# Reordering of work across the scalar, vector and tensor queues in the software-pipelined image-and-text fusion layer

A Trainium2 kernel in raw Bass, reviewed for correctness before it was run.

## The reference

~~~python
import numpy as np
import jax
import jax.numpy as jnp
def _softmax(x, axis=-1):
    return jax.nn.softmax(x, axis=axis)
def _gelu(x):
    return jax.nn.gelu(x, approximate=True)
def _silu(x):
    return jax.nn.silu(x)
def _sigmoid(x):
    return jax.nn.sigmoid(x)
def _layernorm(x, axis=-1, eps=1e-05):
    m = jnp.mean(x, axis=axis, keepdims=True)
    v = jnp.var(x, axis=axis, keepdims=True)
    return (x - m) / jnp.sqrt(v + eps)
def _scatter_add(tgt, idx, src, axis=0):
    return tgt.at[idx].add(src)
def _segment_sum(src, seg, n):
    return jax.ops.segment_sum(src, seg, n)
kernel_name = 'mk_early_fusion_d1_tok_img1024_r4_79979d'
def setup_inputs(seed: int=0):
    np.random.seed(seed)
    _w = jnp.asarray
    def _rec_inputs():
        import jax
        import jax.numpy as jnp
        _rk = jax.random.key(seed)
        x = -0.00016672 + 0.999947 * jax.random.normal(jax.random.fold_in(_rk, 1), (16, 3, 96, 96), jnp.float32)
        txt = -6.04713e-11 + 0.999984 * jax.random.normal(jax.random.fold_in(_rk, 2), (16, 77, 256), jnp.float32)
        return (x, txt)
    x, txt = _rec_inputs()
    def _L0_tok_setup():
        import jax, jax.numpy as jnp
        import numpy as np
        PATCH = 16
        EPS = 1e-05
        def _patchify(x, p):
            B, C, H, W = x.shape
            hp, wp = (H // p, W // p)
            x = x.reshape(B, C, hp, p, wp, p)
            x = x.transpose(0, 2, 4, 1, 3, 5)
            return x.reshape(B, hp * wp, C * p * p)
        key = jax.random.key(seed)
        ks = jax.random.split(key, 6)
        B, C, H = (64, 3, 96)
        E = 256
        P = PATCH
        N = (H // P) ** 2
        D = C * P * P
        x = jax.random.normal(ks[0], (B, C, H, H), dtype=jnp.float32)
        W = jax.random.normal(ks[1], (D, E), dtype=jnp.float32) * (1.0 / np.sqrt(D))
        b = jnp.zeros((E,), dtype=jnp.float32)
        cls_token = jax.random.normal(ks[2], (1, 1, E), dtype=jnp.float32) * 0.02
        pos_embedding = jax.random.normal(ks[3], (1, N + 1, E), dtype=jnp.float32) * 0.02
        gamma = jnp.ones((E,), dtype=jnp.float32)
        beta = jnp.zeros((E,), dtype=jnp.float32)
        return {'x': x, 'W': W, 'b': b, 'cls_token': cls_token, 'pos_embedding': pos_embedding, 'gamma': gamma, 'beta': beta}
    _L0_tok_all = _L0_tok_setup()
    _L0_tok_in = {k: v for k, v in _L0_tok_all.items() if k in ('W', 'b', 'cls_token', 'pos_embedding', 'gamma', 'beta')}
    del _L0_tok_all
    def _L0_attn_setup():
        import jax, jax.numpy as jnp
        import numpy as np
        from math import sqrt
        N_HEAD = 16
        W_SCALE = 0.02
        def _reference_tuple_inner(x, W_dq, W_uq, W_dkv, W_uk, W_uv, W_o):
            B, T, C = x.shape
            nh = N_HEAD
            hs = C // nh
            n_kvl = W_dkv.shape[0]
            k_eff = (W_dq.T @ W_uq.T @ W_uk).reshape(nh, hs, n_kvl)
            v_eff = jnp.transpose((W_uv.T @ W_o.T).reshape(n_kvl, nh, hs), (1, 0, 2))
            c_kv = x @ W_dkv.T
            q = x @ W_dq.T @ W_uq.T
            q = q.reshape(B, T, nh, hs)
            q_lat = jnp.einsum('bqhd,hdl->bhql', q, k_eff)
            attn = jnp.einsum('bhql,bkl->bhqk', q_lat, c_kv) / sqrt(hs)
            causal = jnp.tril(jnp.ones((T, T), dtype=bool))
            attn = jnp.where(causal[None, None], attn, -jnp.inf)
            attn = jax.nn.softmax(attn, axis=-1)
            y_lat = jnp.einsum('bhqk,bkl->bhql', attn, c_kv)
            y = jnp.einsum('bhql,hld->bqhd', y_lat, v_eff).reshape(B, T, C)
            return (y, c_kv)
        key = jax.random.key(seed)
        ks = jax.random.split(key, 7)
        B, T, C = (2, 512, 256)
        QL, KVL = (128, 128)
        return {'x': jax.random.normal(ks[0], (B, T, C), dtype=jnp.float32), 'W_dq': jax.random.normal(ks[1], (QL, C), dtype=jnp.float32) * W_SCALE, 'W_uq': jax.random.normal(ks[2], (C, QL), dtype=jnp.float32) * W_SCALE, 'W_dkv': jax.random.normal(ks[3], (KVL, C), dtype=jnp.float32) * W_SCALE, 'W_uk': jax.random.normal(ks[4], (C, KVL), dtype=jnp.float32) * W_SCALE, 'W_uv': jax.random.normal(ks[5], (C, KVL), dtype=jnp.float32) * W_SCALE, 'W_o': jax.random.normal(ks[6], (C, C), dtype=jnp.float32) * W_SCALE}
    _L0_attn_all = _L0_attn_setup()
    _L0_attn_in = {k: v for k, v in _L0_attn_all.items() if k in ('W_dq', 'W_uq', 'W_dkv', 'W_uk', 'W_uv', 'W_o')}
    del _L0_attn_all
    def _L0_ffn_setup():
        import jax, jax.numpy as jnp
        import numpy as np
        HIDDEN = 256
        INNER = 1024
        def _weight_quant(w):
            scale = 1.0 / jnp.clip(jnp.mean(jnp.abs(w)), 1e-05)
            wq = jnp.clip(jnp.round(w * scale), -1.0, 1.0) / scale
            return w + jax.lax.stop_gradient(wq - w)
        def _act_quant(x):
            scale = 127.0 / jnp.clip(jnp.max(jnp.abs(x), axis=-1, keepdims=True), 1e-05)
            xq = jnp.clip(jnp.round(x * scale), -128.0, 127.0) / scale
            return x + jax.lax.stop_gradient(xq - x)
        def _bitlinear(x, w):
            return jnp.einsum('bsi,oi->bso', _act_quant(x), _weight_quant(w))
        key = jax.random.key(seed)
        k0, k1, k2, k3 = jax.random.split(key, 4)
        x = jax.random.normal(k0, (4, 512, HIDDEN), dtype=jnp.float32)
        w_gate = jax.random.normal(k1, (INNER, HIDDEN), dtype=jnp.float32) / np.sqrt(HIDDEN)
        w_up = jax.random.normal(k2, (INNER, HIDDEN), dtype=jnp.float32) / np.sqrt(HIDDEN)
        w_down = jax.random.normal(k3, (HIDDEN, INNER), dtype=jnp.float32) / np.sqrt(INNER)
        return {'x': x, 'w_gate': w_gate, 'w_up': w_up, 'w_down': w_down}
    _L0_ffn_all = _L0_ffn_setup()
    _L0_ffn_in = {k: v for k, v in _L0_ffn_all.items() if k in ('w_gate', 'w_up', 'w_down')}
    del _L0_ffn_all
    return {'x': x, 'txt': txt, 'L0_tok_W': _L0_tok_in['W'], 'L0_tok_b': _L0_tok_in['b'], 'L0_tok_cls_token': _L0_tok_in['cls_token'], 'L0_tok_pos_embedding': _L0_tok_in['pos_embedding'], 'L0_tok_gamma': _L0_tok_in['gamma'], 'L0_tok_beta': _L0_tok_in['beta'], 'L0_attn_W_dq': _L0_attn_in['W_dq'], 'L0_attn_W_uq': _L0_attn_in['W_uq'], 'L0_attn_W_dkv': _L0_attn_in['W_dkv'], 'L0_attn_W_uk': _L0_attn_in['W_uk'], 'L0_attn_W_uv': _L0_attn_in['W_uv'], 'L0_attn_W_o': _L0_attn_in['W_o'], 'L0_ffn_w_gate': _L0_ffn_in['w_gate'], 'L0_ffn_w_up': _L0_ffn_in['w_up'], 'L0_ffn_w_down': _L0_ffn_in['w_down']}
def reference(x, txt, L0_tok_W, L0_tok_b, L0_tok_cls_token, L0_tok_pos_embedding, L0_tok_gamma, L0_tok_beta, L0_attn_W_dq, L0_attn_W_uq, L0_attn_W_dkv, L0_attn_W_uk, L0_attn_W_uv, L0_attn_W_o, L0_ffn_w_gate, L0_ffn_w_up, L0_ffn_w_down):
    import jax
    import jax.numpy as jnp
    def _L0_tok_ref(x, W, b, cls_token, pos_embedding, gamma, beta):
        import jax, jax.numpy as jnp
        import numpy as np
        PATCH = 16
        EPS = 1e-05
        def _patchify(x, p):
            B, C, H, W = x.shape
            hp, wp = (H // p, W // p)
            x = x.reshape(B, C, hp, p, wp, p)
            x = x.transpose(0, 2, 4, 1, 3, 5)
            return x.reshape(B, hp * wp, C * p * p)
        B = x.shape[0]
        patches = _patchify(x, PATCH)
        tok = jnp.einsum('bnd,de->bne', patches, W) + b
        cls = jnp.broadcast_to(cls_token, (B, 1, tok.shape[-1]))
        h = jnp.concatenate([cls, tok], axis=1) + pos_embedding
        mu = jnp.mean(h, axis=-1, keepdims=True)
        var = jnp.mean(jnp.square(h - mu), axis=-1, keepdims=True)
        out = (h - mu) * jax.lax.rsqrt(var + EPS) * gamma + beta
        return out
    def _L0_attn_ref(x, W_dq, W_uq, W_dkv, W_uk, W_uv, W_o):
        import jax, jax.numpy as jnp
        import numpy as np
        from math import sqrt
        N_HEAD = 16
        W_SCALE = 0.02
        def _reference_tuple_inner(x, W_dq, W_uq, W_dkv, W_uk, W_uv, W_o):
            B, T, C = x.shape
            nh = N_HEAD
            hs = C // nh
            n_kvl = W_dkv.shape[0]
            k_eff = (W_dq.T @ W_uq.T @ W_uk).reshape(nh, hs, n_kvl)
            v_eff = jnp.transpose((W_uv.T @ W_o.T).reshape(n_kvl, nh, hs), (1, 0, 2))
            c_kv = x @ W_dkv.T
            q = x @ W_dq.T @ W_uq.T
            q = q.reshape(B, T, nh, hs)
            q_lat = jnp.einsum('bqhd,hdl->bhql', q, k_eff)
            attn = jnp.einsum('bhql,bkl->bhqk', q_lat, c_kv) / sqrt(hs)
            causal = jnp.tril(jnp.ones((T, T), dtype=bool))
            attn = jnp.where(causal[None, None], attn, -jnp.inf)
            attn = jax.nn.softmax(attn, axis=-1)
            y_lat = jnp.einsum('bhqk,bkl->bhql', attn, c_kv)
            y = jnp.einsum('bhql,hld->bqhd', y_lat, v_eff).reshape(B, T, C)
            return (y, c_kv)
        return _reference_tuple_inner(x, W_dq, W_uq, W_dkv, W_uk, W_uv, W_o)[0]
    def _L0_ffn_ref(x, w_gate, w_up, w_down):
        import jax, jax.numpy as jnp
        import numpy as np
        HIDDEN = 256
        INNER = 1024
        def _weight_quant(w):
            scale = 1.0 / jnp.clip(jnp.mean(jnp.abs(w)), 1e-05)
            wq = jnp.clip(jnp.round(w * scale), -1.0, 1.0) / scale
            return w + jax.lax.stop_gradient(wq - w)
        def _act_quant(x):
            scale = 127.0 / jnp.clip(jnp.max(jnp.abs(x), axis=-1, keepdims=True), 1e-05)
            xq = jnp.clip(jnp.round(x * scale), -128.0, 127.0) / scale
            return x + jax.lax.stop_gradient(xq - x)
        def _bitlinear(x, w):
            return jnp.einsum('bsi,oi->bso', _act_quant(x), _weight_quant(w))
        gate = jax.nn.silu(_bitlinear(x, w_gate))
        up = _bitlinear(x, w_up)
        return _bitlinear(gate * up, w_down)
    h = _L0_tok_ref(x, L0_tok_W, L0_tok_b, L0_tok_cls_token, L0_tok_pos_embedding, L0_tok_gamma, L0_tok_beta)
    h = jnp.concatenate([h, txt], axis=1)
    h = h + _L0_attn_ref(_layernorm(h, axis=-1), L0_attn_W_dq, L0_attn_W_uq, L0_attn_W_dkv, L0_attn_W_uk, L0_attn_W_uv, L0_attn_W_o)
    h = h + _L0_ffn_ref(_layernorm(h, axis=-1), L0_ffn_w_gate, L0_ffn_w_up, L0_ffn_w_down)
    return h
_drawn_inputs = setup_inputs
def setup_inputs(seed=0):
    import zlib
    import numpy as np
    out = dict(_drawn_inputs(seed))
    spreads = {'L0_tok_b': (0.0, 0.1), 'L0_tok_gamma': (1.0, 0.2), 'L0_tok_beta': (0.0, 0.1)}
    factors = {'L0_attn_W_dq': 8.0,
     'L0_attn_W_uq': 8.0,
     'L0_attn_W_dkv': 8.0,
     'L0_attn_W_uk': 8.0,
     'L0_attn_W_uv': 8.0,
     'L0_attn_W_o': 8.0,
     'L0_ffn_w_gate': 4.345,
     'L0_ffn_w_up': 4.194,
     'L0_ffn_w_down': 4.189}
    for name, (base, spread) in spreads.items():
        noise = np.random.default_rng([zlib.crc32(name.encode()), seed]).standard_normal(out[name].shape)
        drawn = base * np.exp(spread * noise) if base else spread * noise
        out[name] = jnp.asarray(drawn.astype(out[name].dtype))
    for name, factor in factors.items():
        out[name] = (out[name] * factor).astype(out[name].dtype)
    return out
~~~

## The kernel before

This version passed the check below.

Parts that the change does not touch are left out, as marked.

~~~python
from contextlib import ExitStack
import concourse.bass as bass
from concourse import mybir
F32 = mybir.dt.float32
BF16 = mybir.dt.bfloat16
ALU = mybir.AluOpType
ACT = mybir.ActivationFunctionType
AX_X = mybir.AxisListType.X
P = 128
BATCH = 16
PAIRS = BATCH // 2
PATCH = 16
SIDE = 6
NPATCH = SIDE * SIDE
IMG = NPATCH + 1
TXT = 77
T = IMG + TXT
E = 256
EK = E // P
PK = 3 * PATCH * PATCH // P
B_AT = 64
ROWS = B_AT + IMG
HEADS = 16
HS = E // HEADS
LAT = 128
BANKS = 4
HPB = HEADS // BANKS
PARTS = 3
COPIES = 8
SHIFT = P - T
INNER = 1024
IK = INNER // P
HALF = INNER // 2
EPS = 1e-5
TINY = 1e-5
QMAX = 127.0
MAGIC = 1.5 * 2.0 ** 23
NEG = -1e30
def fusion_kernel(nc, patches, txt, tok_w, tok_b, cls, pos, gamma, beta, w_dq, w_uqT, w_dkv, w_uk,
                  w_uv, w_oT, w_gateT, w_upT, w_downT, identity, masks, out):
    with ExitStack() as ctx:
        def sb(name, shape, dt=F32):
            return ctx.enter_context(nc.sbuf_tensor(name, shape, dt))
        def psum(name, shape):
            return ctx.enter_context(nc.psum_tensor(name, shape, F32))
        def sem(name):
            return ctx.enter_context(nc.semaphore(name))
# ... lines 48 to 51 left out
        maxmask = sb("maxmask", [P, 2, HPB, T], BF16)
        w_emb = sb("w_emb", [P, PK, E])
        tokbias = sb("tokbias", [P, E])
        posrow = sb("posrow", [P, E])
# ... lines 56 to 79 left out
        h = sb("h", [P, BATCH, E])
        pat = sb("pat", [P, PK, ROWS])
        emb = sb("emb", [P, E])
        embn = sb("embn", [P, E])
# ... lines 84 to 210 left out
        N_CONST, N_TOK, N_ROW, N_ATTN, N_FFN, N_TXT = 80, 16, 96, 96, 48, 48
        ZERO_ROWS = 2
# ... lines 213 to 254 left out
        def _(pool):
# ... lines 256 to 262 left out
            pool.wait_ge(set_pool, 5)
            def embed(i):
                pool.wait_ge(s_emv, i + 1)
                pool.tensor_tensor(e_ve[0:ROWS], e_mv[0:ROWS, 1:2], eps_t[0:ROWS, 0:1], ALU.add).then_inc(s_eve, 1)
# ... lines 267 to 283 left out
            def ln2(i, x):
# ... lines 285 to 287 left out
                pool.tensor_tensor(f_rs[0:T], f_ve[0:T], nhalf[0:T, 0:1], ALU.pow).then_inc(s_frs, 1)
            def iteration(i, last=False):
                part_c(i, 0)
                part_c(i, 1)
                if i is not 0:
                    ln2(i - 1, 1)
                if not last:
                    embed(i + 1)
                    ln1(i + 1)
                ln2(i, 0)
            embed(0)
            ln1(0)
            iteration(0)
            with pool.Fori(1, PAIRS - 1) as i:
                iteration(i)
            iteration(PAIRS - 1, last=True)
            ln2(PAIRS - 1, 1)
        @block.scalar
        def _(act):
# ... lines 307 to 324 left out
            act.wait_ge(wq_ps, 1)
            act.activation(w_qkv[:, :, 0:E], G_ps[:].rearrange("p (k e) -> p k e", k=EK), ACT.Copy,
                           scale=HS ** -0.5).then_inc(wq_sb, 1)
            act.copy(wqT[:].rearrange("p k e -> p (k e)"), U_ps[:]).then_inc(wq_sb, 1)
            act.wait_ge(keff_ps, 1)
            act.copy(kv_eff[:], G_ps[:]).then_inc(keff_sb, 1)
            act.wait_ge(wkv_ps, 1)
            act.copy(w_qkv[:, 0, E:3 * E], U_ps[:]).then_inc(wkv_sb, 1)
            act.wait_ge(wkv_ps, 2)
            act.copy(w_qkv[:, 1, E:3 * E], G_ps[:]).then_inc(wkv_sb, 1)
            def evac_xnT(i):
                act.wait_ge(s_xnT_ps, i + 1)
                act.copy(xnT[:].rearrange("p k t -> p (k t)"), M0[:, 0:EK * 2 * T]).then_inc(s_xnT, 1)
            def part_a(i, x):
                act.wait_ge(s_qk_ps, i * 2 + x + 1)
                q = M1[0:T].rearrange("p (s h o d) -> p s h o d", s=2, h=HEADS, o=1)
                act.copy(stk[0:T, x, 0, :, 0:3], q[:, 0].broadcast_to([T, HEADS, 3, HS])).then_inc(s_parta, 1)
                act.copy(stk[0:T, x, 1, :, 0:7:3], q[:, 1].broadcast_to([T, HEADS, 3, HS])).then_inc(s_parta, 1)
            def part_b(i, x):
                act.wait_ge(s_rest, i * 2 + x + 1)
                r = rest[0:T, x].rearrange("p (s h o d) -> p s h o d", s=2, h=HEADS, o=1)
                act.copy(stk[0:T, x, 0, :, 3:6], r[:, 0].broadcast_to([T, HEADS, 3, HS])).then_inc(s_partb, 1)
                act.copy(stk[0:T, x, 1, :, 1:8:3], r[:, 1].broadcast_to([T, HEADS, 3, HS])).then_inc(s_partb, 1)
            def evac_stack(i, x):
                for n in range(4):
                    act.wait_ge(s_stk_ps, (i * 2 + x) * 4 + n + 1)
                    act.copy(stT[:, n % 2, n // 2, 0:8 * T], St_ps[:, n, 0:8 * T]).then_inc(s_stk, 1)
            def evac_max(i, x):
                act.wait_ge(s_nmT_ps, i * 2 + x + 1)
                act.copy(maxmask[0:BANKS * PARTS, x].rearrange("p c t -> p (c t)"),
                         M1_h[0:BANKS * PARTS, 0:HPB * T]).then_inc(s_nmT, 1)
            def evac_v(i):
                act.wait_ge(s_v_ps, i + 1)
                act.copy(vone[0:T, :, :, 0:HS],
                         M0[0:T].rearrange("p (x h d) -> p x h d", x=2, h=HEADS)).then_inc(s_v, 1)
            def exp(i, x):
                for n in range(2):
                    act.wait_ge(s_st_ps, (i * 2 + x) * 2 + n + 1)
                    if not (i is 0 and x == 0):
                        act.wait_ge(s_y_ps, i * 2 + x)
                    act.activation(prob[0:T, 2 * n:2 * n + 2].rearrange("p g c t -> p g (c t)"),
                                   S_ps[0:T, 2 * n:2 * n + 2, 0:4 * T], ACT.Exp).then_inc(s_prob, 1)
            def tanh(i, x, n):
                act.wait_ge(s_gu_ps, (i * 2 + x) * 2 + n + 1)
                act.activation(th[0:T, n], G_ps[0:T], ACT.Tanh, scale=xs[0:T, 2:3]).then_inc(s_th, 1)
            def evac_hT(i, x):
                act.wait_ge(s_hT_ps, i * 2 + x + 1)
                act.copy(hT[:].rearrange("p k t -> p (k t)"), fT_ps[:, 0:IK * T]).then_inc(s_hT, 1)
            def quant(i, x):
                act.wait_ge(s_hs, (i * 2 + x) * 5 + 4)
                act.activation(hq[0:T], hid[0:T], ACT.Copy, scale=hs[0:T, 4:5], bias=MAGIC).then_inc(s_hq, 1)
            def iteration(i, last=False):
                ffn = i is not 0
                part_b(i, 0)
                part_a(i, 1)
                if ffn:
                    tanh(i - 1, 0, 0)
                evac_v(i)
                part_b(i, 1)
                evac_stack(i, 0)
                if ffn:
                    tanh(i - 1, 0, 1)
                    quant(i - 1, 0)
                evac_max(i, 0)
                exp(i, 0)
                if ffn:
                    evac_hT(i - 1, 0)
                evac_stack(i, 1)
                if not last:
                    evac_xnT(i + 1)
                if ffn:
                    tanh(i - 1, 1, 0)
                    tanh(i - 1, 1, 1)
                evac_max(i, 1)
                exp(i, 1)
                if ffn:
                    quant(i - 1, 1)
                    evac_hT(i - 1, 1)
                if not last:
                    part_a(i + 1, 0)
            evac_xnT(0)
            part_a(0, 0)
            iteration(0)
            with act.Fori(1, PAIRS - 1) as i:
                iteration(i)
            iteration(PAIRS - 1, last=True)
            for x in range(2):
                tanh(PAIRS - 1, x, 0)
                tanh(PAIRS - 1, x, 1)
                quant(PAIRS - 1, x)
                evac_hT(PAIRS - 1, x)
        @block.vector
        def _(dve):
            dve.wait_ge(ld_row, N_ROW)
            dve.tensor_tensor(tokbias[0:ROWS], tokbias[0:ROWS], posrow[0:ROWS], ALU.add).then_inc(set_dve, 1)
            def embed_stats(i):
                dve.wait_ge(s_emb_ps, i + 1)
                dve.tensor_tensor(emb[0:ROWS], emb_ps[0:ROWS], tokbias[0:ROWS], ALU.add).then_inc(s_emb, 1)
                dve.wait_ge(ld_txt, N_TXT)
                dve.wait_ge(s_emb, i + 1)
                dve.bn_stats(e_st[0:ROWS], emb[0:ROWS]).then_inc(s_est, 1)
                dve.wait_ge(ld_txt, N_TXT)
                dve.wait_ge(s_est, i + 1)
                dve.bn_aggr(e_mv[0:ROWS], e_st[0:ROWS]).then_inc(s_emv, 1)
            def embed_norm(i):
                dve.wait_ge(s_ers, i + 1)
                dve.tensor_scalar(embn[0:ROWS], emb[0:ROWS], e_mv[0:ROWS, 0:1], e_rs[0:ROWS, 0:1],
                                  ALU.subtract, ALU.mult).then_inc(s_embn, 1)
                dve.wait_ge(s_embn, i + 1)
                dve.tensor_tensor(emb[0:ROWS], embn[0:ROWS], gam[0:ROWS], ALU.mult).then_inc(s_embg, 1)
                dve.wait_ge(s_embg, i + 1)
                for x, at in ((0, 0), (1, B_AT)):
                    dve.tensor_tensor(hrow(i, x, at, at + IMG), emb[at:at + IMG], bet[at:at + IMG],
                                      ALU.add).then_inc(s_h[x], 1)
            def ln1_stats(i):
                for x in range(2):
                    dve.wait_ge(ld_txt, N_TXT)
                    dve.wait_ge(s_h[x], i + 1)
                    dve.bn_stats(a_st[0:T, x], hrow(i, x)).then_inc(s_ast[x], 1)
                for x in range(2):
                    dve.wait_ge(ld_txt, N_TXT)
                    dve.wait_ge(s_ast[x], i + 1)
                    dve.bn_aggr(a_mv[0:T, x], a_st[0:T, x]).then_inc(s_amv, 1)
            def ln1_norm(i):
                dve.wait_ge(s_ars, i + 1)
                if i is not 0:
                    dve.wait_ge(s_xnT_ps, i)
                for x in range(2):
                    dve.tensor_scalar(xn[0:T, x], hrow(i, x), a_mv[0:T, x, 0:1], a_rs[0:T, x:x + 1],
                                      ALU.subtract, ALU.mult).then_inc(s_xn, 1)
            def take_rest(i, x):
                n = i * 2 + x
                dve.wait_ge(s_parta, n * 2 + 2)
                dve.tensor_tensor(rest[0:T, x].rearrange("p (s h d) -> p s h d", s=2, h=HEADS),
                                  M1[0:T].rearrange("p (s h d) -> p s h d", s=2, h=HEADS),
                                  stk[0:T, x, :, :, 0], ALU.subtract).then_inc(s_rest, 1)
            def row_max(i, x):
                for j in range(BANKS):
                    dve.wait_ge(s_s_ps, (i * 2 + x) * 4 + j + 1)
                    dve.tensor_reduce(nmax[0:T, j * HPB:(j + 1) * HPB],
                                      S_ps[0:T, j, 0:HPB * T].rearrange("p (c k) -> p c k", c=HPB),
                                      AX_X, ALU.max, negate=True).then_inc(s_nmax, 1)
            def split_max(i, x):
                n = i * 2 + x
                dve.wait_ge(s_nmax, n * 4 + 4)
                whole = nmax[0:T].rearrange("p (j c) -> p j c", j=BANKS)
                left = nmax_r[0:T].rearrange("p (j c) -> p j c", j=BANKS)
                a, b, c = (nmax_p[0:T, :, :, k].rearrange("p c j -> p j c") for k in range(PARTS))
                dve.tensor_copy(a, whole).then_inc(s_nmp, 1)
                dve.wait_ge(s_nmp, n * 4 + 1)
                dve.tensor_tensor(left, whole, a, ALU.subtract).then_inc(s_nmp, 1)
                dve.wait_ge(s_nmp, n * 4 + 2)
                dve.tensor_copy(b, left).then_inc(s_nmp, 1)
                dve.wait_ge(s_nmp, n * 4 + 3)
                dve.tensor_tensor(c, left, b, ALU.subtract).then_inc(s_nmp, 1)
            def attn_out(i, x):
                dve.wait_ge(s_y_ps, i * 2 + x + 1)
                dve.reciprocal(rsum[0:T], Y_ps[0:T, :, HS]).then_inc(s_rsum, 1)
# ... lines 483 to 487 left out
                dve.tensor_tensor(hrow(i, x), hrow(i, x), y[0:T], ALU.add).then_inc(s_h2, 1)
            def ln2_stats(i, x):
                n = i * 2 + x
                dve.wait_ge(ld_txt, N_TXT)
# ... lines 492 to 504 left out
                dve.tensor_scalar(xs[0:T, 1:2], xs[0:T, 0:1], TINY, None, ALU.max).then_inc(s_xs, 1)
                dve.wait_ge(s_xs, n * 6 + 2)
                dve.reciprocal(xs[0:T, 4:5], xs[0:T, 1:2]).then_inc(s_xs, 1)
                dve.tensor_scalar(xs[0:T, 2:3], xs[0:T, 1:2], w_fac[0:T, 0:1], None, ALU.mult).then_inc(s_xs, 1)
                dve.tensor_scalar(xs[0:T, 3:4], xs[0:T, 1:2], xs[0:T, 1:2], w_fac[0:T, 1:2],
                                  ALU.mult, ALU.mult).then_inc(s_xs, 1)
                dve.wait_ge(s_xs, n * 6 + 3)
                dve.tensor_scalar(xs[0:T, 5:6], xs[0:T, 4:5], QMAX, None, ALU.mult).then_inc(s_xs, 1)
                dve.wait_ge(s_xs, n * 6 + 6)
                dve.tensor_scalar(fq[0:T], fx[0:T], xs[0:T, 5:6], MAGIC, ALU.mult, ALU.add).then_inc(s_fq, 1)
                dve.wait_ge(s_fq, n + 1)
                dve.tensor_scalar(fqb[0:T], fq[0:T], MAGIC, None, ALU.subtract).then_inc(s_fqb, 1)
            def evac_fxT(i, x):
                dve.wait_ge(s_fxT_ps, i * 2 + x + 1)
                dve.tensor_copy(fxT[:].rearrange("p k t -> p (k t)"), fT_ps[:, 0:EK * T]).then_inc(s_fxT, 1)
            def gate_up(i, x, n):
                c = (i * 2 + x) * 2 + n
                dve.wait_ge(s_th, c + 1)
                dve.scalar_tensor_tensor(ga[0:T, n], th[0:T, n], 1.0, G_ps[0:T], ALU.add, ALU.mult).then_inc(s_ga, 1)
                dve.wait_ge(s_ga, c + 1)
                dve.tensor_tensor(hid[0:T, n * HALF:(n + 1) * HALF], ga[0:T, n], U_ps[0:T],
                                  ALU.mult).then_inc(s_hid, 1)
            def hidden_scale(i, x):
                n = i * 2 + x
                dve.wait_ge(s_hid, n * 2 + 2)
                dve.tensor_reduce(hs[0:T, 0:1], hid[0:T], AX_X, ALU.max, apply_absolute_value=True).then_inc(s_hs, 1)
                dve.wait_ge(s_hs, n * 5 + 1)
                dve.tensor_scalar(hs[0:T, 1:2], hs[0:T, 0:1], xs[0:T, 3:4], TINY, ALU.mult, ALU.max).then_inc(s_hs, 1)
                dve.wait_ge(s_hs, n * 5 + 2)
                dve.reciprocal(hs[0:T, 2:3], hs[0:T, 1:2]).then_inc(s_hs, 1)
                dve.wait_ge(s_hs, n * 5 + 3)
                dve.tensor_scalar(hs[0:T, 4:5], hs[0:T, 2:3], xs[0:T, 3:4], QMAX, ALU.mult, ALU.mult).then_inc(s_hs, 1)
                dve.tensor_scalar(hs[0:T, 5:6], hs[0:T, 1:2], w_fac[0:T, 2:3], None, ALU.mult).then_inc(s_hs, 1)
            def hidden_int(i, x):
                n = i * 2 + x
                dve.wait_ge(s_hq, n + 1)
                dve.tensor_scalar(hqb[0:T], hq[0:T], MAGIC, None, ALU.subtract).then_inc(s_hqb, 1)
            def ffn_out(i, x):
                n = i * 2 + x
                dve.wait_ge(s_d_ps, n + 1)
                dve.wait_ge(s_hs, n * 5 + 5)
                if i is not 0:
                    dve.wait_ge(stored, i * 64)
                dve.scalar_tensor_tensor(res[0:T, x], D_ps[0:T], hs[0:T, 5:6], hrow(i, x),
                                         ALU.mult, ALU.add).then_inc(s_res, 1)
            dve.wait_ge(set_dve, 1)
            dve.wait_ge(ld_tok, 3 * 16)
            embed_stats(0)
            embed_norm(0)
            dve.wait_ge(ld_txt, N_TXT)
            ln1_stats(0)
            ln1_norm(0)
            take_rest(0, 0)
            def weight_scales():
                dve.wait_ge(ld_ffn, N_FFN)
                for n, w in enumerate((wg_f, wu_f, wd_f)):
                    dve.tensor_reduce(w_abs[:, n:n + 1], w[:], AX_X, ALU.add, apply_absolute_value=True).then_inc(wabs, 1)
                dve.wait_ge(wsum, 1)
                dve.tensor_scalar(w_mean[:, 0:3], U_ps[:, 0:3], 1.0 / (E * INNER), TINY, ALU.mult, ALU.max).then_inc(wscale, 1)
                dve.wait_ge(wscale, 1)
                dve.reciprocal(w_inv[:, 0:3], w_mean[:, 0:3]).then_inc(wscale, 1)
                dve.tensor_scalar(w_fac[:, 0:1], w_mean[:, 0:1], 0.5 / QMAX, None, ALU.mult).then_inc(wscale, 1)
                dve.tensor_scalar(w_fac[:, 1:2], w_mean[:, 0:1], w_mean[:, 1:2], 0.5 / QMAX / QMAX,
                                  ALU.mult, ALU.mult).then_inc(wscale, 1)
                dve.tensor_scalar(w_fac[:, 2:3], w_mean[:, 2:3], 1.0 / QMAX, None, ALU.mult).then_inc(wscale, 1)
            def ternary(n, w, wt):
                flat = wt[:].rearrange("p k e -> p (k e)")
                dve.wait_ge(wscale, 5)
                dve.tensor_scalar(w[:], w[:], w_inv[:, n:n + 1], MAGIC, ALU.mult, ALU.add).then_inc(wstep, 1)
                dve.wait_ge(wstep, 2 * n + 1)
                dve.tensor_scalar(flat, w[:], MAGIC, 1.0, ALU.subtract, ALU.min).then_inc(wstep, 1)
                dve.wait_ge(wstep, 2 * n + 2)
                dve.tensor_scalar(flat, flat, -1.0, None, ALU.max).then_inc(wternary, 1)
            def iteration(i, last=False):
                ffn = i is not 0
                if ffn:
                    evac_fxT(i - 1, 0)
                take_rest(i, 1)
                if ffn:
                    attn_out(i - 1, 1)
                    ln2_stats(i - 1, 1)
                    gate_up(i - 1, 0, 0)
                else:
                    weight_scales()
                row_max(i, 0)
                split_max(i, 0)
                if ffn:
                    gate_up(i - 1, 0, 1)
                    hidden_scale(i - 1, 0)
                if not last:
                    embed_stats(i + 1)
                if ffn:
                    ffn_in(i - 1, 1)
                    hidden_int(i - 1, 0)
                else:
                    ternary(0, wg_f, wg)
                if not last:
                    embed_norm(i + 1)
                    ln1_stats(i + 1)
                if ffn:
                    evac_fxT(i - 1, 1)
                    ffn_out(i - 1, 0)
                else:
                    ternary(1, wu_f, wu)
                if not last:
                    ln1_norm(i + 1)
                if ffn:
                    gate_up(i - 1, 1, 0)
                row_max(i, 1)
                split_max(i, 1)
                if ffn:
                    gate_up(i - 1, 1, 1)
                attn_out(i, 0)
                if ffn:
                    hidden_scale(i - 1, 1)
                ln2_stats(i, 0)
                if ffn:
                    hidden_int(i - 1, 1)
                else:
                    ternary(2, wd_f, wd)
                ffn_in(i, 0)
                if ffn:
                    ffn_out(i - 1, 1)
                if not last:
                    take_rest(i + 1, 0)
            iteration(0)
            with dve.Fori(1, PAIRS - 1) as i:
                iteration(i)
            iteration(PAIRS - 1, last=True)
            evac_fxT(PAIRS - 1, 0)
            attn_out(PAIRS - 1, 1)
            ln2_stats(PAIRS - 1, 1)
            gate_up(PAIRS - 1, 0, 0)
            gate_up(PAIRS - 1, 0, 1)
            hidden_scale(PAIRS - 1, 0)
            hidden_int(PAIRS - 1, 0)
            ffn_in(PAIRS - 1, 1)
            evac_fxT(PAIRS - 1, 1)
            ffn_out(PAIRS - 1, 0)
            gate_up(PAIRS - 1, 1, 0)
            gate_up(PAIRS - 1, 1, 1)
            hidden_scale(PAIRS - 1, 1)
            hidden_int(PAIRS - 1, 1)
            ffn_out(PAIRS - 1, 1)
        @block.tensor
        def _(pe):
            def transpose_xn(i):
                pe.wait_ge(s_xn, i * 2 + 2)
                pe.wait_ge(s_emb, i + 1)
                for x in range(2):
                    for k in range(EK):
                        mm = pe.transpose(M0[:, (k * 2 + x) * T:(k * 2 + x + 1) * T],
                                          xn[0:T, x, k * P:(k + 1) * P], ident[0:T, 0:T])
                mm.then_inc(s_xnT_ps, 1)
            def project_qk(i, x):
                if x == 0:
                    pe.wait_ge(s_xnT, i + 1)
                    if i is not 0:
                        pe.wait_ge(s_nmT, i * 2)
                else:
                    pe.wait_ge(s_rest, i * 2 + 1)
                for k in range(EK):
                    mm = pe.matmul(M1[0:T], xnT[:, k, x * T:(x + 1) * T], w_qkv[:, k, 0:2 * E],
                                   start=k == 0, stop=k == EK - 1)
                mm.then_inc(s_qk_ps, 1)
            def project_v(i):
                if i is not 0:
                    pe.wait_ge(s_y, i * 2)
                for x in range(2):
                    for k in range(EK):
                        mm = pe.matmul(M0[0:T, x * E:(x + 1) * E], xnT[:, k, x * T:(x + 1) * T],
                                       w_qkv[:, k, 2 * E:3 * E], start=k == 0, stop=k == EK - 1)
                mm.then_inc(s_v_ps, 1)
            def stack(i, x):
                n = i * 2 + x
                pe.wait_ge(s_partc, n * 2 + 2)
                for m in range(4):
                    if m % 2 == 0 and not (i is 0 and x == 0):
                        pe.wait_ge(s_prob, n * 2 - 1 + m // 2)
                    for hd in range(8):
                        mm = pe.transpose(St_ps[:, m, hd * T:(hd + 1) * T],
                                          stk[0:T, x, m % 2, m // 2 * 8 + hd].rearrange("p g d -> p (g d)"),
                                          ident_h[0:T, 0:T])
                    mm.then_inc(s_stk_ps, 1)
            def scores(i, x):
                for j in range(BANKS):
                    if j % 2 == 0:
                        pe.wait_ge(s_stk, (i * 2 + x) * 4 + j + 2)
                    pe.matmul(S_ps[:, j, 0:HPB * T], picks[:, BANKS],
                              mask_sb[:, x:x + 1].broadcast_to([P, HPB, T]), start=True, stop=False)
                    for c in range(HPB):
                        at = (j % 2 * HPB + c) * T
                        mm = pe.matmul(S_ps[:, j, c * T:(c + 1) * T], stT[:, 0, j // 2, at:at + P], stT[:, 1, j // 2, at:at + T],
                                       start=False, stop=c == HPB - 1)
                    mm.then_inc(s_s_ps, 1)
            def scores_T(i, x):
                for j in range(BANKS):
                    pe.wait_ge(s_nmax, (i * 2 + x) * 4 + j + 1)
                    for c in range(HPB):
                        at = (j % 2 * HPB + c) * T
                        pe.matmul(S_ps[:, j, c * T:(c + 1) * T], stT[:, 1, j // 2, at:at + P], stT[:, 0, j // 2, at:at + T],
                                  start=c == 0, stop=False)
# ... lines 707 to 712 left out
            def add_max_mask(i, x):
                pe.wait_ge(s_nmT, i * 2 + x + 1)
                for j in range(BANKS):
                    mm = pe.matmul(S_ps[:, j, 0:HPB * T], picks[:, j],
                                   maxmask[:, x].rearrange("p c t -> p (c t)"), start=False, stop=True)
                    if j % 2:
                        mm.then_inc(s_st_ps, 1)
            def values(i, x, last=False):
                pe.wait_ge(s_prob, (i * 2 + x) * 2 + 2)
                pe.wait_ge(s_v, i + 1)
                if not last:
                    pe.wait_ge(s_xnT, i + 2)
                if x == 1:
# ... lines 726 to 729 left out
                mm.then_inc(s_y_ps, 1)
            def embed(i, a=0, b=PK):
                if a == 0:
                    pe.wait_ge(ld_pat, (i + 1) * 16)
                    if i is not 0:
                        pe.wait_ge(s_v, i)
                for k in range(a, b):
                    mm = pe.matmul(emb_ps[0:ROWS], pat[:, k], w_emb[:, k], start=k == 0, stop=k == PK - 1)
                if b == PK:
                    mm.then_inc(s_emb_ps, 1)
            def transpose_fx(i, x):
                n = i * 2 + x
                pe.wait_ge(s_fqb, n + 1)
                if not (i is 0 and x == 0):
                    pe.wait_ge(s_hT, n)
                for k in range(EK):
                    mm = pe.transpose(fT_ps[:, k * T:(k + 1) * T], fqb[0:T, k * P:(k + 1) * P], ident_h[0:T, 0:T])
                mm.then_inc(s_fxT_ps, 1)
            def gate_up(i, x, n):
                c = (i * 2 + x) * 2 + n
                if n == 0:
                    pe.wait_ge(s_fxT, i * 2 + x + 1)
                    if not (i is 0 and x == 0):
                        pe.wait_ge(s_res, i * 2 + x)
                else:
                    pe.wait_ge(s_hid, c)
                for ps, w in ((G_ps, wg), (U_ps, wu)):
                    for k in range(EK):
                        mm = pe.matmul(ps[0:T], fxT[:, k], w[:, k, n * HALF:(n + 1) * HALF],
                                       start=k == 0, stop=k == EK - 1)
                mm.then_inc(s_gu_ps, 1)
            def transpose_hid(i, x):
                pe.wait_ge(s_hqb, i * 2 + x + 1)
                for k in range(IK):
                    mm = pe.transpose(fT_ps[:, k * T:(k + 1) * T], hqb[0:T, k * P:(k + 1) * P], ident_h[0:T, 0:T])
                mm.then_inc(s_hT_ps, 1)
            def down(i, x):
                pe.wait_ge(s_hT, i * 2 + x + 1)
                for k in range(IK):
                    mm = pe.matmul(D_ps[0:T], hT[:, k], wd[:, k], start=k == 0, stop=k == IK - 1)
                mm.then_inc(s_d_ps, 1)
            pe.wait_ge(ld_tok, 3 * 16)
            embed(0)
            pe.wait_ge(ld_const, N_CONST)
            pe.wait_ge(ld_attn, N_ATTN)
            for o in range(EK):
                pe.matmul(G_ps[:, o * E:(o + 1) * E], dq_sb[:, o * P:(o + 1) * P], uqT_sb[:], start=True, stop=True)
            for o in range(EK):
                mm = pe.matmul(U_ps[:, o * E:(o + 1) * E], uqT_sb[:, o * P:(o + 1) * P], dq_sb[:], start=True, stop=True)
            mm.then_inc(wq_ps, 1)
            pe.wait_ge(wq_sb, 2)
            for k in range(EK):
                pe.matmul(G_ps[:, 0:E], uk_sb[:, k], wqT[:, k], start=k == 0, stop=k == EK - 1)
            for k in range(EK):
                mm = pe.matmul(G_ps[:, E:2 * E], uv_sb[:, k], oT_sb[:, k], start=k == 0, stop=k == EK - 1)
            mm.then_inc(keff_ps, 1)
            pe.wait_ge(keff_sb, 1)
            for k, ps in enumerate((U_ps, G_ps)):
                pe.matmul(ps[:], dkv_sb[:, k * P:(k + 1) * P], kv_eff[:], start=True, stop=True).then_inc(wkv_ps, 1)
            pe.wait_ge(set_pool, 5)
            transpose_xn(0)
            pe.wait_ge(wkv_sb, 2)
            project_qk(0, 0)
            def iteration(i, last=False):
                ffn = i is not 0
                project_qk(i, 1)
                if ffn:
                    gate_up(i - 1, 0, 0)
                project_v(i)
                stack(i, 0)
                if ffn:
                    gate_up(i - 1, 0, 1)
                else:
                    pe.wait_ge(wabs, 3)
                    pe.matmul(U_ps[:, 0:3], ones[:], w_abs[:, 0:3], start=True, stop=True).then_inc(wsum, 1)
                scores(i, 0)
                if not last:
                    embed(i + 1, 0, PK // 2)
                scores_T(i, 0)
                if not last:
                    embed(i + 1, PK // 2, PK)
                pe.wait_ge(s_rest, i * 2 + 2)
                transpose_max(i, 0)
                add_max_mask(i, 0)
                if ffn:
                    transpose_hid(i - 1, 0)
                    down(i - 1, 0)
                    transpose_fx(i - 1, 1)
                stack(i, 1)
                if ffn:
                    gate_up(i - 1, 1, 0)
                if not last:
                    transpose_xn(i + 1)
                scores(i, 1)
                if ffn:
                    gate_up(i - 1, 1, 1)
                values(i, 0, last)
                scores_T(i, 1)
                transpose_max(i, 1)
                add_max_mask(i, 1)
                if ffn:
                    transpose_hid(i - 1, 1)
                    down(i - 1, 1)
                if not last:
                    project_qk(i + 1, 0)
                transpose_fx(i, 0)
                values(i, 1, last)
            iteration(0)
            pe.wait_ge(wternary, 3)
            with pe.Fori(1, PAIRS - 1) as i:
                iteration(i)
            iteration(PAIRS - 1, last=True)
            for x in range(2):
                if x == 1:
                    transpose_fx(PAIRS - 1, 1)
                gate_up(PAIRS - 1, x, 0)
                gate_up(PAIRS - 1, x, 1)
                transpose_hid(PAIRS - 1, x)
                down(PAIRS - 1, x)
def kernel(x, txt, L0_tok_W, L0_tok_b, L0_tok_cls_token, L0_tok_pos_embedding, L0_tok_gamma, L0_tok_beta,
           L0_attn_W_dq, L0_attn_W_uq, L0_attn_W_dkv, L0_attn_W_uk, L0_attn_W_uv, L0_attn_W_o,
           L0_ffn_w_gate, L0_ffn_w_up, L0_ffn_w_down):
    import ml_dtypes
    import numpy as np
    import concourse.bacc as bacc
    from concourse.bass_utils import run_bass_kernel_spmd as run
    img = np.asarray(x).reshape(PAIRS, 2, 3, SIDE, PATCH, SIDE, PATCH).transpose(0, 1, 2, 4, 6, 3, 5)
    img = img.reshape(PAIRS, 2, PK, P, NPATCH).transpose(0, 3, 2, 1, 4)
    patches = np.zeros((PAIRS, P, PK, ROWS), img.dtype)
    patches[..., 1:IMG] = img[:, :, :, 0]
    patches[..., B_AT + 1:ROWS] = img[:, :, :, 1]
    order = np.arange(T)
    order_b = np.concatenate([order[IMG:IMG + B_AT], order[0:IMG], order[ROWS:T]])
    masks = np.zeros((P, P * (BANKS + 2) + 2 * (1 + HPB) * T), ml_dtypes.bfloat16)
    masks[:, 0:P] = np.eye(P)
    for j in range(BANKS + 1):
        masks[SHIFT:P, P * (j + 1):P * (j + 1) + T] = np.eye(T)
        if j < BANKS:
            masks[j * PARTS:(j + 1) * PARTS, P * (j + 1):P * (j + 1) + T] = 1.0
    for n, o in enumerate((order, order_b)):
        at = P * (BANKS + 2) + n * (1 + HPB) * T
        m = np.where(o[None, :] > o[:, None], NEG, 0.0)
        masks[SHIFT:P, at:at + T] = m
        masks[SHIFT:P, at + T:at + (1 + HPB) * T] = np.tile(m.T, (1, HPB))
    arrays = {
        "patches": patches, "txt": txt, "tok_w": L0_tok_W, "tok_b": L0_tok_b, "cls": L0_tok_cls_token,
        "pos": L0_tok_pos_embedding, "gamma": L0_tok_gamma, "beta": L0_tok_beta, "w_dq": L0_attn_W_dq,
        "w_uqT": L0_attn_W_uq.T, "w_dkv": L0_attn_W_dkv, "w_uk": L0_attn_W_uk, "w_uv": L0_attn_W_uv,
        "w_oT": L0_attn_W_o.T, "w_gateT": L0_ffn_w_gate.T, "w_upT": L0_ffn_w_up.T, "w_downT": L0_ffn_w_down.T,
        "identity": np.eye(P, dtype=np.float32), "masks": masks,
    }
    arrays = {k: np.ascontiguousarray(v) for k, v in arrays.items()}
    nc = bacc.Bacc("TRN2", target_bir_lowering=False, num_devices=1)
    args = {k: nc.dram_tensor(k, v.shape, mybir.dt.from_np(v.dtype), kind="ExternalInput").ap()
            for k, v in arrays.items()}
    out = nc.dram_tensor("out", (BATCH, T, E), F32, kind="ExternalOutput").ap()
    fusion_kernel(nc, out=out, **args)
    r = run(nc, [arrays], core_ids=[0])
    return r.results[0]["out"]
~~~

## The change

The change shortens the critical path of the pair-by-pair pipeline without touching its arithmetic. The next pair's query/key projection, its first evacuation (`part_a`) and `take_rest` start earlier. `values(i, 1)` runs ahead of the down projection, and attention output for the previous pair comes before `take_rest(i, 1)`. The six embedding matmuls for the next pair are cut into three groups of two, placed where the tensor engine would otherwise wait for the row max, the evacuation of the max transpose, or the transposed hidden tile.

~~~diff
--- before.py
+++ after.py
@@ -398,11 +398,12 @@
                 evac_max(i, 1)
                 exp(i, 1)
                 if ffn:
                     quant(i - 1, 1)
+                if not last:
+                    part_a(i + 1, 0)
+                if ffn:
                     evac_hT(i - 1, 1)
-                if not last:
-                    part_a(i + 1, 0)
             evac_xnT(0)
             part_a(0, 0)
             iteration(0)
             with act.Fori(1, PAIRS - 1) as i:
@@ -578,12 +579,12 @@
             def iteration(i, last=False):
                 ffn = i is not 0
                 if ffn:
                     evac_fxT(i - 1, 0)
-                take_rest(i, 1)
-                if ffn:
                     attn_out(i - 1, 1)
                     ln2_stats(i - 1, 1)
+                take_rest(i, 1)
+                if ffn:
                     gate_up(i - 1, 0, 0)
                 else:
                     weight_scales()
                 row_max(i, 0)
@@ -621,13 +622,13 @@
                 if ffn:
                     hidden_int(i - 1, 1)
                 else:
                     ternary(2, wd_f, wd)
+                if not last:
+                    take_rest(i + 1, 0)
                 ffn_in(i, 0)
                 if ffn:
                     ffn_out(i - 1, 1)
-                if not last:
-                    take_rest(i + 1, 0)
             iteration(0)
             with dve.Fori(1, PAIRS - 1) as i:
                 iteration(i)
             iteration(PAIRS - 1, last=True)
@@ -803,17 +804,20 @@
                     pe.wait_ge(wabs, 3)
                     pe.matmul(U_ps[:, 0:3], ones[:], w_abs[:, 0:3], start=True, stop=True).then_inc(wsum, 1)
                 scores(i, 0)
                 if not last:
-                    embed(i + 1, 0, PK // 2)
+                    embed(i + 1, 0, 2)
                 scores_T(i, 0)
-                if not last:
-                    embed(i + 1, PK // 2, PK)
                 pe.wait_ge(s_rest, i * 2 + 2)
                 transpose_max(i, 0)
+                if not last:
+                    embed(i + 1, 2, 4)
                 add_max_mask(i, 0)
                 if ffn:
                     transpose_hid(i - 1, 0)
+                if not last:
+                    embed(i + 1, 4, PK)
+                if ffn:
                     down(i - 1, 0)
                     transpose_fx(i - 1, 1)
                 stack(i, 1)
                 if ffn:
@@ -826,15 +830,16 @@
                 values(i, 0, last)
                 scores_T(i, 1)
                 transpose_max(i, 1)
                 add_max_mask(i, 1)
+                if not last:
+                    project_qk(i + 1, 0)
                 if ffn:
                     transpose_hid(i - 1, 1)
+                values(i, 1, last)
+                if ffn:
                     down(i - 1, 1)
-                if not last:
-                    project_qk(i + 1, 0)
                 transpose_fx(i, 0)
-                values(i, 1, last)
             iteration(0)
             pe.wait_ge(wternary, 3)
             with pe.Fori(1, PAIRS - 1) as i:
                 iteration(i)
~~~

## The check

The check is the build for the chip, then a run in the instruction-level simulator with its race detector on. The run must end, and the outputs must be finite and agree with the reference within bounds. The ways it can end:

A. it passes
B. a data race: two accesses to the same memory (SBUF, PSUM or DRAM) that nothing orders, a PSUM bank conflict among them
C. a semaphore race: a wait that different increments can meet, or an increment or clear that is not ordered with a wait and can change what the wait sees
D. deadlock or hang: instructions wait on each other for ever, whether the build finds the cycle, the simulator stops, or the run times out
E. NaN or inf turns up in an output or on the way
F. wrong values: finite, but they differ from the reference by more than the check allows
G. a read of memory that was never written or still holds another tile's data, or an access out of bounds
H. the build refuses the kernel: no space, an operand or instruction that the hardware rules do not allow, or a check of the builder such as low-precision accumulation
I. the chip stops the program with an error

## The review, before the run

The diff only moves calls, so every wait value is unchanged. The risk is a cycle between queues, or an ordering that the old sequence gave implicitly.

**Tail of the iteration.**
- PE now runs `add_max_mask(i,1)`, `project_qk(i+1,0)`, `transpose_hid(i-1,1)`, `values(i,1)`, `down(i-1,1)`, `transpose_fx(i,0)`.
- `project_qk(i+1,0)` needs `s_nmT >= 2(i+1)`. `add_max_mask(i,1)` has just waited for that, so M1 is free.
- ACT runs `quant(i-1,1)`, `part_a(i+1,0)`, `evac_hT(i-1,1)`, which matches the new PE order.
- DVE reaches `take_rest(i+1,0)` after `hidden_int(i-1,1)`, so `transpose_hid(i-1,1)` is fed. `ffn_out(i-1,1)` comes later and needs `down`, which needs only earlier work. There is no cycle here.

**Buffers at the tail.**
- `transpose_fx(i,0)` still waits `s_hT >= 2i` before it overwrites `fT_ps`.
- `gate_up(i,0,0)` still waits `s_res >= 2i` before it reuses the bank of `D_ps`.
- `hqb` is rewritten only after `quant`, which follows the previous `evac_hT` on ACT.
- `stk` slot 0 is rewritten after `s_qk_ps`, which PE raises after `stack(i,0)`.
- `rest` slot 0 is rewritten after `part_a(i+1,0)`, and that follows the old `part_b` and `part_c` through the same chain.

**Head of the iteration.** DVE runs `attn_out(i-1,1)` and `ln2_stats(i-1,1)` before `take_rest(i,1)`. They need `values(i-1,1)`, which PE finished in the trip before. `project_v(i)` needs `s_y >= 2i`, which now comes sooner. This is safe.

**Split embedding, memory.** The waits show that `emb_ps` shares M0: `embed` waits on `s_v`, and `transpose_xn` waits on `s_emb`. The calls between the pieces write `S_ps`, M1 and `fT_ps`. The waits place `fT_ps` with the gate/up banks, so the open accumulation is not cleared.

**Split embedding, ordering.** This place deserves the least trust. PK is 3·16·16/128 = 6, so the last piece is `embed(i + 1, 4, PK)`. Only that piece raises `s_emb_ps`, through `if b == PK`. It now stands behind `transpose_hid(i - 1, 0)`, which waits `pe.wait_ge(s_hqb, i * 2 + x + 1)`.

On DVE the middle of the iteration is unchanged:
- `hidden_scale(i - 1, 0)`
- `embed_stats(i + 1)`
- `ffn_in(i - 1, 1)`
- `hidden_int(i - 1, 0)`

`embed_stats` opens with `dve.wait_ge(s_emb_ps, i + 1)`, and only `hidden_int` raises `s_hqb`.

Trip i = 1 with numbers:
- After `embed(0)` and `embed(1)`, `s_emb_ps` is 2. `s_hqb` is 0.
- PE issues `embed(2, 0, 2)`, `scores_T`, `transpose_max`, `embed(2, 2, 4)` and `add_max_mask(1,0)`. It then stops in `transpose_hid(0,0)` at `s_hqb >= 1`.
- DVE finishes `hidden_scale(0,0)` and stops in `embed_stats(2)` at `s_emb_ps >= 3`.
- The third increment needs `embed(2, 4, 6)`, which is behind PE's wait. The first `s_hqb` increment needs `hidden_int(0,0)`, which is behind DVE's wait.

No other engine raises either semaphore. ACT runs on to `evac_hT(0,0)` and waits for `s_hT_ps >= 1`. Pool waits in `embed(2)` for `s_emv >= 3`. All four compute queues are then stuck.

The old order finished the embedding before `transpose_max(i,0)`, so DVE was always fed before PE asked for `s_hqb`. Trip 0 is spared, because with `ffn` false PE skips `transpose_hid`.

**Other ends.** Shapes, dtypes, operands and numerics are unchanged, so a build refusal or wrong values has little to stand on. Nothing in trip 0 looks unordered, so a race report ahead of the stall is unlikely.

Chances: A 2%, B 2%, C 1%, D 93%, E 0.3%, F 0.7%, G 0.3%, H 0.5%, I 0.2%.

Forecast: D.

## The result

The version deadlocked.

~~~text
DeadlockException: Deadlock detected!
simulate(): machine quiescent with 44 timeline(s) still parked — deadlock:
  core 0 I-1673: parked on DeviceAcquire { device: Engine { engine: PE, component: WAIT_STAGE }, role: OTHER, parts: DeviceParts { mask: 65535, mode: 0 } }
  core 0 I-1673: parked on SemWait { wait: SyncWait { sync_type: semaphore, id: 176, ant_name: Some("s_hqb"), wait_mode: sem_ge_reg, wait_value: None, wait_reg: Some("PE_tmp_1532") }, receive_overhead_ns: 29 }
  core 0 I-1674: parked on DeviceAcquire { device: Engine { engine: PE, component: WAIT_STAGE }, role: OTHER, parts: DeviceParts { mask: 65535, mode: 0 } }
  core 0 I-1675: parked on DeviceAcquire { device: Engine { engine: PE, component: WAIT_STAGE }, role: OTHER, parts: DeviceParts { mask: 65535, mode: 0 } }
  core 0 I-1676: parked on DeviceAcquire { device: Engine { engine: PE, component: WAIT_STAGE }, role: OTHER, parts: DeviceParts { mask: 65535, mode: 0 } }
  core 0 I-1677: parked on DeviceAcquire { device: Engine { engine: PE, component: WAIT_STAGE }, role: OTHER, parts: DeviceParts { mask: 65535, mode: 0 } }
  core 0 I-1678: parked on DeviceAcquire { device: Engine { engine: PE, component: WAIT_STAGE }, role: OTHER, parts: DeviceParts { mask: 65535, mode: 0 } }
  core 0 I-1679: parked on DeviceAcquire { device: Engine { engine: PE, component: WAIT_STAGE }, role: OTHER, parts: DeviceParts { mask: 65535, mode: 0 } }
  core 0 I-1680: parked on DeviceAcquire { device: Engine { engine: PE, component: WAIT_STAGE }, role: OTHER, parts: DeviceParts { mask: 65535, mode: 0 } }
  core 0 I-1689: parked on DeviceAcquire { device: Engine { engine: PE, component: ISSUE_QUEUE }, role: OTHER, parts: DeviceParts { mask: 65535, mode: 0 } }
  core 0 I-204: parked o
~~~

## The repair

A later version passed the same check. Against the failing version:

~~~diff
--- before.py
+++ after.py
@@ -586,30 +586,30 @@
                 if ffn:
                     gate_up(i - 1, 0, 0)
                 else:
                     weight_scales()
                 row_max(i, 0)
                 split_max(i, 0)
                 if ffn:
                     gate_up(i - 1, 0, 1)
                     hidden_scale(i - 1, 0)
-                if not last:
-                    embed_stats(i + 1)
-                if ffn:
                     ffn_in(i - 1, 1)
                     hidden_int(i - 1, 0)
+                if not last:
+                    embed_stats(i + 1)
+                if ffn:
+                    evac_fxT(i - 1, 1)
                 else:
                     ternary(0, wg_f, wg)
                 if not last:
                     embed_norm(i + 1)
                     ln1_stats(i + 1)
                 if ffn:
-                    evac_fxT(i - 1, 1)
                     ffn_out(i - 1, 0)
                 else:
                     ternary(1, wu_f, wu)
                 if not last:
                     ln1_norm(i + 1)
                 if ffn:
                     gate_up(i - 1, 1, 0)
                 row_max(i, 1)
                 split_max(i, 1)
~~~

## Which parts matter

Each of these was run through the same check:

- only the part of the repair at lines 595 to 595 (from `if not last:`) of the failing version: failed with a data race ("RaceCondition: Single-core race (core 0) / READ(fx) without proper synchronization with prior op WRITE(fx) which is DVE instruction #115, but this READ is only synchronized with DVE instructions through #113. / Prior Instruction I-841 : DVE TensorScalarPtr wait:S[s_frs]>=R[DVE_tmp_715] out=[dt.float32@fx_set:[[256, 114], [1, 256]]] in=[dt.float32@h_set:R[DVE_tmp_727][[4096, 114], [1, 256]], dt.float32@f_mv_set:[[2, 114], [1, 1]], dt.float32@f_rs_set:[[1, 114], [1, 1]]] op0=AluOpType.subtract reverse0=False op1=AluOpType.mult reverse1=False apply_transpos")
- only the part of the repair at lines 598 to 599 (from `ffn_in(i - 1, 1)`) of the failing version: deadlocked, as before
- only the part of the repair at lines 606 to 606 (from `evac_fxT(i - 1, 1)`) of the failing version: deadlocked, as before
- the repair without its part at lines 595 to 595 (from `if not last:`) of the failing version: deadlocked, as before
- the repair without its part at lines 598 to 599 (from `ffn_in(i - 1, 1)`) of the failing version: failed with a data race ("RaceCondition: Single-core race (core 0) / READ(fx) without proper synchronization with prior op WRITE(fx) which is DVE instruction #115, but this READ is only synchronized with DVE instructions through #113. / Prior Instruction I-841 : DVE TensorScalarPtr wait:S[s_frs]>=R[DVE_tmp_715] out=[dt.float32@fx_set:[[256, 114], [1, 256]]] in=[dt.float32@h_set:R[DVE_tmp_727][[4096, 114], [1, 256]], dt.float32@f_mv_set:[[2, 114], [1, 1]], dt.float32@f_rs_set:[[1, 114], [1, 1]]] op0=AluOpType.subtract reverse0=False op1=AluOpType.mult reverse1=False apply_transpos")
- the repair without its part at lines 606 to 606 (from `evac_fxT(i - 1, 1)`) of the failing version: failed with a data race ("PsumBankConflict: PSUM bank conflict (core 0): DVE READ(G_ps) and the earlier PE WRITE(G_ps) both use PSUM bank 4, partitions 0-31, and nothing orders them: the earlier instruction is PE instruction #485 and engine DVE is only synchronized with PE instructions through #481. Two engines may not access one 2048-byte PSUM bank within the same 32-partition quadrant at the same time, reads included and whether or not their bytes overlap (here partitions 0-113 on PE and 0-127 on DVE): the bank is one single-ported RAM per partition and the hardware does not ar")

## Why

**The fault.** Two queues each wait for an increment that stands later in the other queue.

On PE, in code order, the failing version has `transpose_hid(i - 1, 0)`, then `embed(i + 1, 4, PK)`. The first opens with `pe.wait_ge(s_hqb, i * 2 + x + 1)`. The second alone raises `s_emb_ps` for the next pair, through `if b == PK:`.

On DVE, in code order, `embed_stats(i + 1)` comes first and `hidden_int(i - 1, 0)` later. The first opens with `dve.wait_ge(s_emb_ps, i + 1)`. The second raises `s_hqb`.

So PE waits for DVE's later `hidden_int`, and DVE waits for PE's later `embed`.

**Counts.** Trip 0 is spared: `ffn` is false and PE skips `transpose_hid`. In trip 1 the call is `transpose_hid(0, 0)`, which needs `s_hqb` at 0·2 + 0 + 1 = 1, and the value is 0. `embed(0)` and `embed(1)` have left `s_emb_ps` at 2, while `embed_stats(2)` needs 3.

The tool shows the PE side: I-1673 is parked on `"s_hqb"` with `wait_mode: sem_ge_reg`, and later PE instructions are queued behind it. A threshold held in a register fits the `Fori` body. The printed text is cut off before any DVE wait on `s_emb_ps`, so that side rests on the code.

The version before ended the embedding with `embed(i + 1, PK // 2, PK)` ahead of `transpose_max(i, 0)`. DVE's wait could therefore be met before PE asked for `s_hqb`.

**The repair.** On DVE it puts `ffn_in(i - 1, 1)` and `hidden_int(i - 1, 0)` ahead of `embed_stats(i + 1)`, and `evac_fxT(i - 1, 1)` directly after it. Now the one wait inside `hidden_int` is on `s_hq`, from ACT's `quant(i - 1, 0)`, which needs `hidden_scale(i - 1, 0)`, earlier on DVE. PE gets `s_hqb`, finishes the embedding, and `embed_stats` proceeds. The cycle is gone, so this is a cure.

**The runs of parts.** The results fit a cut in which line 595 inserts the two calls, lines 598–599 replace the old copies with `evac_fxT`, and line 606 deletes the old `evac_fxT`. That cut is inferred.
- Part 595 alone, or all but 598–599, leaves `ffn_in` and `hidden_int` twice. The deadlock does not appear; a race on `fx` is reported first, which fits waits met by the other copy's increments.
- Without 595, or with 598–599 alone, the two calls are missing from the body, and it still deadlocks.
- 606 alone leaves the cycle untouched and deadlocks.
- All but 606 leaves `evac_fxT` twice. The second raises `s_fxT` once more, which in the next trip can release PE's `gate_up(i - 1, 0, 0)` before DVE's `evac_fxT(i - 1, 0)` has read; this fits the conflict on `G_ps`: PE on partitions 0-113, DVE on 0-127, provided that `fT_ps` shares that bank.

Line 595 is therefore the part that breaks the cycle. The other two remove the copies that the moves would otherwise leave, and by that cut 598–599 also inserts `evac_fxT` in its new place.

**Not settled.** No run moves `hidden_int` alone, or moves `ffn_in` and `hidden_int` once and leaves `evac_fxT` in its old place. By the code, `hidden_int` is the only call that must cross `embed_stats`; the other two moves look like scheduling (not run). Putting `embed(i + 1, 4, PK)` back ahead of `transpose_hid(i - 1, 0)` on PE should also break the cycle (not run).

The ACT change, the moved `take_rest` and `attn_out` calls, the first two embedding pieces and the new PE tail all remain in the passing version and are not the cause.

## On a chip

The kernel would hang on a chip too: each engine runs its own instruction stream, and neither queue can reach the increment that the other needs. The Trainium skill page "Debugging Trainium Hangs" lists an unsatisfiable set of semaphore waits among the causes of a hang, and "TensorE: Matmul & The Clock Gate" says that only weight loads are pulled ahead while matmuls stay in program order. No chip run is shown.

## The review in hindsight

The forecast was right and named the cycle, of which the printed tool text shows the PE side. The deciding step was to note that the completing piece `embed(i + 1, 4, PK)` now stood behind `transpose_hid(i - 1, 0)`, and then to list the unchanged middle of the DVE queue, where `embed_stats(i + 1)` precedes `hidden_int(i - 1, 0)`. Working trip 1 with values, `s_emb_ps` at 2 against 3 and `s_hqb` at 0 against 1, closed the argument. The wait on `s_hqb` at the head of PE's parked instructions is the one it predicted.

The moves it cleared, at the tail on PE, ACT and DVE and at the head on DVE, all survive in the version that passed. Its placing of `fT_ps` with the gate/up banks was an inference from waits; the bank message in the run without line 606 fits it. No real flaw shows.

## What to carry to other kernels

When a call that raises a semaphore is moved later in one queue, list every wait it now stands behind, and check that the engine meeting those waits does not first wait for the moved call. When a call is split and only its last piece increments, follow that last piece. Count with the first trip in which all the conditional calls are present: here trip 0 skipped the wait on `s_hqb`, and the cycle closed only where `ffn` was true. When repairing by reordering, move each call once: the two partial repairs that put `ffn_in` and `hidden_int` in the new place but kept the old copies ended in a reported data race instead of the deadlock.
